# A change to a kernel

A Trainium2 kernel in Tile. Each change is traced through the code before it is run; then its result is given, and at the end why.

## The inputs

The reference program's inputs, by name, type and shape:

~~~text
x: float32 [4, 1024, 256]
ctx_1024: float32 [4, 154, 256]
L0_attn_norm_w: float32 [256]
L0_attn_in_proj_w: float32 [256, 1024]
L0_attn_A_proj_w: float32 [512, 512]
L0_attn_A_proj_b: float32 [512]
L0_attn_A_base: float32 [16]
L0_attn_B_proj_w: float32 [512, 16]
L0_attn_C_proj_w: float32 [512, 16]
L0_attn_D: float32 [512]
L0_attn_out_proj_w: float32 [512, 256]
L0_xattn_Wq: float32 [256, 256]
L0_xattn_bq: float32 [256]
L0_xattn_Wk: float32 [256, 256]
L0_xattn_bk: float32 [256]
L0_xattn_Wv: float32 [256, 256]
L0_xattn_bv: float32 [256]
L0_xattn_Wo: float32 [256, 256]
L0_xattn_bo: float32 [256]
L0_ffn_ln1_g: float32 [256]
L0_ffn_ln1_b: float32 [256]
L0_ffn_ln2_g: float32 [256]
L0_ffn_ln2_b: float32 [256]
L0_ffn_Wq: float32 [256, 256]
L0_ffn_bq: float32 [256]
L0_ffn_Wk: float32 [256, 256]
L0_ffn_bk: float32 [256]
L0_ffn_Wv: float32 [256, 256]
L0_ffn_bv: float32 [256]
L0_ffn_Wo: float32 [256, 256]
L0_ffn_bo: float32 [256]
L0_ffn_Wr: float32 [256, 8]
L0_ffn_br: float32 [8]
L0_ffn_e_w1: float32 [8, 256, 1024]
L0_ffn_e_b1: float32 [8, 1024]
L0_ffn_e_w2: float32 [8, 1024, 256]
L0_ffn_e_b2: float32 [8, 256]
~~~

## The kernel

This version passes the check below. Parts that the changes do not touch are left out, as marked.

~~~python
from contextlib import ExitStack
import concourse.bass as bass
import concourse.tile as tile
from concourse import mybir
from concourse._compat import with_exitstack
from concourse.masks import make_causal_mask, make_identity
F32 = mybir.dt.float32
BF16 = mybir.dt.bfloat16
AF = mybir.ActivationFunctionType
ALU = mybir.AluOpType
AX = mybir.AxisListType
PSUM = bass.MemoryType.PSUM
P = 128
B, T, D = 4, 1024, 256
NT = B * T // P
TB = T // P
DIN, NS = 512, 16
LC, LV = 16, 4
S = 154
SK = S // 2
H, HD = 16, 16
# ... lines 22 to 28 stand in the diff
MASK = -1e30
BLK = 512
NJ = BLK // P
NC = BLK // LC
NTOK = B * T
XW = 260
TOPK = 2
MB = 256
# ... lines 37 to 42 left out
def decoder_layer(ctx: ExitStack, tc: tile.TileContext, out: bass.AP, a: dict):
# ... lines 44 to 46 left out
    const = ctx.enter_context(tc.tile_pool(name="const", bufs=1))
    small = ctx.enter_context(tc.tile_pool(name="small", bufs=2))
    xs = const.tile([P, NT, D], F32, name="xs")
    for b in range(B):
        nc.sync.dma_start(out=xs[:, b * TB : (b + 1) * TB, :], in_=xf[:, b * TB : (b + 1) * TB, :])
    ident = const.tile([P, P], F32, name="ident")
# ... lines 53 to 74 left out
    free = const.tile([P, E], F32, name="free")
# ... lines 76 to 78 left out
    dram = ctx.enter_context(tc.tile_pool(name="dram", bufs=1, space=bass.MemoryType.DRAM))
    routed = dram.tile([E * NTOK, XW], F32, name="routed")
# ... lines 81 to 88 left out
    with tc.tile_pool(name="fill", bufs=1) as fp:
# ... lines 90 to 93 left out
    def rstd(out_, var, eps):
        nc.vector.tensor_scalar(out_, var, eps, None, ALU.add)
        return nc.gpsimd.tensor_tensor(out_, out_, minus_half[:, : out_.shape[1]], ALU.pow)
    def stats(src, n, tag):
        mv = small.tile([P, n, 2], F32, tag=f"mv_{tag}", name=f"mv_{tag}")
        for j in range(n):
            st = small.tile([P, 6], F32, tag="bnst", name="bnst", bufs=4)
            nc.vector.bn_stats(st, src[:, j, :])
            nc.vector.bn_aggr(mv[:, j, :], st)
        return mv
    def norm(dst, src, n, tag):
        mv = stats(src, n, tag)
        r = small.tile([P, n], F32, tag=f"r_{tag}", name=f"r_{tag}")
        rstd(r, mv[:, :, 1], EPS_LN)
        for j in range(n):
            nc.vector.tensor_scalar(
                dst[:, j, :], src[:, j, :], mv[:, j, 0:1], r[:, j : j + 1], ALU.subtract, ALU.mult
            )
    def merge(*lists):
        at = [((i + 0.5) / len(x), k, i) for k, x in enumerate(lists) for i in range(len(x))]
        for _, k, i in sorted(at):
# ... lines 115 to 126 left out
    with ExitStack() as ss:
        wp = ss.enter_context(tc.tile_pool(name="s_w", bufs=1))
# ... lines 129 to 131 left out
        pp = ss.enter_context(tc.tile_pool(name="s_prep", bufs=2))
        sp = ss.enter_context(tc.tile_pool(name="s_scan", bufs=1))
        ps_p = ss.enter_context(tc.tile_pool(name="s_psp", bufs=4, space=PSUM))
        ps_t = ss.enter_context(tc.tile_pool(name="s_pst", bufs=2, space=PSUM))
        ps_z = ss.enter_context(tc.tile_pool(name="s_psz", bufs=1, space=PSUM))
        def wload(name, shape, src):
            t = wp.tile(shape, F32, name=name)
            nc.scalar.dma_start(out=t, in_=src)
            return t
# ... lines 141 to 163 left out
        for _ in range(4):
# ... lines 165 to 184 left out
        back = wp.tile([P, 8, LC], F32, name="back")
        for x in range(LC):
            nc.vector.tensor_scalar(back[:, :, x], mine, powers[1][:, LC - 1 - x : LC - x], None, ALU.mult)
        ps = ps_t.tile([P, BLK], F32, tag="tp", name="ps_until")
# ... lines 189 to 221 left out
                ms = small.tile([P, NJ], F32, tag="ms", name="ms")
# ... lines 223 to 230 left out
            def turned(k):
                tp = ps_p.tile([P, BLK], F32, tag="pp", name="tp")
                for j in range(NJ):
                    nc.tensor.transpose(tp[:, j * P : (j + 1) * P], u[:, j, k * P : (k + 1) * P], ident)
                nc.scalar.mul(
                    xnT[:, k, :].rearrange("p (a k f) -> p k a f", a=4, f=4),
                    tp.rearrange("p (k a f) -> p k a f", a=4, f=4), nw[:, k : k + 1],
                )
# ... lines 239 to 272 left out
            def spread(t, tab, ps):
                nc.vector.tensor_mul(
                    t.rearrange("p (a k f) -> p a k f", a=4, f=4), ps.rearrange("p (a k f) -> p a k f", a=4, f=4),
                    tab.rearrange("p (a o f) -> p a o f", a=4, o=1).to_broadcast([P, 4, NC, 4]),
                )
# ... lines 278 to 318 left out
                ps = ps_t.tile([P, BLK], F32, tag="tp", name="ps_bt")
# ... lines 320 to 330 left out
                tp = ps_t.tile([P, BLK], F32, tag="tp", name="tp_" + name)
                for c in range(4):
                    nc.tensor.transpose(tp[:, c * P : (c + 1) * P], v(c), ident)
                t = sp.tile([P, BLK], F32, tag="turned", name=name, bufs=8)
# ... lines 335 to 465 left out
        ready, jobs = prepare(0)
        for job in jobs:
            job()
        for blk in range(nblk):
# ... lines 470 to 474 left out
    top = ctx.enter_context(tc.tile_pool(name="top", bufs=1))
    gate = top.tile([P, NT, E], F32, name="gate")
    gsel = top.tile([P, NT, TOPK], F32, name="gsel")
    nsel = top.tile([P, NT], F32, name="nsel")
    g2 = top.tile([P, 2], F32, name="ln2_g")
    nc.sync.dma_start(out=g2, in_=a["L0_ffn_ln2_g"].rearrange("(k p) -> p k", p=P))
    b2 = top.tile([P, 2], F32, name="ln2_b")
# ... lines 482 to 487 left out
    with ExitStack() as ss:
        cp = ss.enter_context(tc.tile_pool(name="a_const", bufs=1))
        ap_ = ss.enter_context(tc.tile_pool(name="a_work", bufs=2))
# ... lines 491 to 493 left out
        ss.enter_context(tc.manual_schedule(engines={mybir.EngineType.PE}))
        def mm_tile(name):
# ... lines 496 to 505 stand in the diff
            nc.gpsimd.memset(vss[i], 1.0)
# ... lines 507 to 520 stand in the diff
            return ap_.tile(shape, F32, tag="late", name=name, bufs=3)
        def lazy(pool, shape, name):
            got = []
            def get():
                if not got:
                    got.append(pool(shape, name))
                return got[0]
            return get
        class Weights:
            def __init__(self, name):
                def square(n):
                    w = cp.tile([P, 2, D], F32, tag=n, name=f"{name}_{n}")
                    nc.sync.dma_start(out=w, in_=a[f"{name}_{n}"].rearrange("(k p) n -> p k n", p=P))
                    return w
                def column(n):
                    v = cp.tile([P, 2], F32, tag=n, name=f"{name}_{n}")
                    nc.sync.dma_start(out=v, in_=a[f"{name}_{n}"].rearrange("(k p) -> p k", p=P))
                    return v
                def row(n):
                    w = cp.tile([P, D], F32, tag=n, name=f"{name}_{n}")
                    nc.sync.dma_start(out=w, in_=a[f"{name}_{n}"].partition_broadcast(P))
                    return w
                self.q, self.k, self.v, self.o = square("Wq"), square("Wk"), square("Wv"), square("Wo")
                self.bq, self.bk, self.bv, self.bo = column("bq"), column("bk"), row("bv"), row("bo")
        def transposed(dst, src, n, k, scale=None, bias=None):
            ps = mm_tile("tp")
            for j in range(n):
                nc.tensor.transpose(ps[:, j * P : (j + 1) * P], src[:, j, k * P : (k + 1) * P], ident)
            if scale is None:
                nc.scalar.copy(dst[:, k, :], ps[:, : n * P])
            else:
# ... lines 552 to 564 stand in the diff
                )
        def values(dst, w, xT, n):
            ps = mm_tile("vals")
# ... lines 568 to 573 left out
            nc.vector.tensor_add(
                dst[:n, :, : H * HV].rearrange("p i (h x) -> p i h x", x=HV)[:, :, :, :HD],
# ... lines 576 to 586 stand in the diff
                for j in range(j0, j0 + 2):
                    for i in range(2):
                        r = slice((2 * pair + i) * HP, (2 * pair + i + 1) * HP)
                        nc.tensor.matmul(
                            ps[:, i, (j - j0) * n : (j - j0 + 1) * n], qT[r, j * P : (j + 1) * P], kT[r, c, :n],
# ... lines 592 to 598 stand in the diff
                n = n_all[j]
                s1 = min(n, s0 + BLK)
                ps = ps_s.tile([P, 2, BLK], F32, tag="sc", name="ps_max")
                for i in range(2):
                    r = slice((2 * pair + i) * HP, (2 * pair + i + 1) * HP)
                    nc.tensor.matmul(
                        ps[:, i, : s1 - s0], qT[r, j * P : (j + 1) * P], kT[r, c, s0:s1], start=True, stop=True
                    )
# ... lines 607 to 622 stand in the diff
                        jobs.append(lambda j0=j0, pair=pair: few(j0, pair))
            else:
                parts = [(min(n - s0, BLK), j, s0) for j, n in enumerate(n_all) for s0 in range(0, n, BLK)]
                for _, j, s0 in sorted(parts, key=lambda x: (-x[0], x[1])):
                    for pair in (0, 1):
                        jobs.append(lambda j=j, s0=s0, pair=pair: many(j, s0, pair))
            return jobs, put
# ... lines 630 to 636 stand in the diff
                nc.tensor.matmul(
                    o[0][g * HP : (g + 1) * HP, off:],
                    vs[:n, kt, (4 * c + g) * HV : (4 * c + g) * HV + HP],
# ... lines 640 to 652 stand in the diff
                cut = diag is not None and kt >= diag
                if pair == 0:
                    waiting.append((unit, kt, n, off, []))
# ... lines 656 to 662 stand in the diff
                    x = pt[:n, :, off : off + P]
                    nc.gpsimd.affine_select(
                        out=x, in_=x, compare_op=ALU.is_ge, fill=0.0, base=0,
                        pattern=[[0, 2], [1, P]], channel_multiplier=-1,
# ... lines 667 to 686 stand in the diff
                for i in range(2):
                    t = slice((j + i) * P, (j + i + 1) * P)
                    for k in range(2):
# ... lines 690 to 697 stand in the diff
            return t
        g1, b1 = (
            wload(n, [P, 2], a[f"L0_ffn_{n}"].rearrange("(k p) -> p k", p=P)) for n in ("ln1_g", "ln1_b")
# ... lines 701 to 715 stand in the diff
            kT = turn("k", kTs)
            vs = turn("v", vss)
            cx = lazy(lambda shape, name: ap_.tile(shape, F32, tag="cx", name=name, bufs=1), [SK, 2, D], "cx")
            def do(f, **kw):
# ... lines 720 to 728 stand in the diff
                ps = mm_tile("cxT")
                for k in range(2):
                    for i in range(2):
                        nc.tensor.transpose(
# ... lines 733 to 771 stand in the diff
            tl = slice(blk * NJ, (blk + 1) * NJ)
            us = [lazy(late, [P, NJ, XW], f"row{i}") for i in range(TOPK)]
            hb = lazy(late, [P, 2, BLK], "hb")
            sel = small.tile([P, NJ, E], BF16, tag="sel", name="sel")
# ... lines 776 to 789 stand in the diff
                    for k in range(2):
                        nc.tensor.matmul(
                            ps[:, j * E : (j + 1) * E], hb()[:, k, j * P : (j + 1) * P], wr[:, k, :],
# ... lines 793 to 803 left out
                nc.vector.tensor_tensor(sel, lg, best[:, :, 1:2].to_broadcast([P, NJ, E]), ALU.is_ge)
                kept = small.tile([P, NJ, E], F32, tag="kept", name="kept")
                nc.vector.tensor_mul(kept, ex, sel)
                total = small.tile([P, NJ, 1], F32, tag="total", name="total")
# ... lines 808 to 825 stand in the diff
                nc.tensor.matmul(
# ... lines 827 to 833 left out
                off = small.tile([P, NJ, E], F32, tag="off", name="off")
                nc.vector.tensor_scalar(off, sel, -BIG, BIG, ALU.mult, ALU.add)
                for i in range(TOPK):
                    at = small.tile([P, NJ, E], F32, tag=f"at{i}", name=f"at{i}")
# ... lines 838 to 847 left out
                    for j in range(NJ):
                        scatter(
                            nc.gpsimd.indirect_dma_start(
                                out=routed, out_offset=bass.IndirectOffsetOnAxis(ap=place_i[:, j : j + 1], axis=0),
                                in_=us[i]()[:, j, :], in_offset=None,
                                bounds_check=E * NTOK - 1, oob_is_err=False,
# ... lines 854 to 867 stand in the diff
            def do(f, **kw):
# ... lines 869 to 926 stand in the diff
        search = [(u, job) for u, ((jobs, _), _) in enumerate(units) for job in jobs]
        begins = [0]
# ... lines 929 to 939 stand in the diff
                return job.mm
            return None
        def fill(left):
# ... lines 943 to 968 stand in the diff
            while found[0] < min(upto, len(search)):
                u, job = search[found[0]]
                if u in firsts:
# ... lines 972 to 979 stand in the diff
        for u, (_, weigh_jobs) in enumerate(units):
            if u in firsts:
# ... lines 982 to 999 stand in the diff
            job.do()
    def expert_block(w1, w2, bias, hT, n, mp, ps_1):
        mid = mp.tile([P, FF // P, n], F32, tag="mid", name="mid")
# ... lines 1003 to 1011 left out
    with ExitStack() as ss:
        rp = ss.enter_context(tc.tile_pool(name="r_tab", bufs=1))
# ... lines 1014 to 1018 left out
        with tc.tile_pool(name="r_ps", bufs=1, space=PSUM) as rps:
# ... lines 1020 to 1030 left out
        begun = rp.tile([P, E, NTOK // MB], F32, name="begun")
# ... lines 1032 to 1060 left out
        with tc.If(many == 0) as branch:
            with ExitStack() as sb:
                wp = sb.enter_context(tc.tile_pool(name="e_w", bufs=2))
                mp = sb.enter_context(tc.tile_pool(name="e_mid", bufs=2))
# ... lines 1065 to 1076 stand in the diff
                                in_=y[:, j, :], in_offset=None,
                                bounds_check=TOPK * NTOK - 1, oob_is_err=False,
                            ),
                            "parts",
                        )
                before = None
                sb.enter_context(tc.manual_schedule(engines={mybir.EngineType.SP}))
                for n in range(NB):
                    e = nc.sync.value_load(tab[0:1, 0, n : n + 1], min_val=0, max_val=E - 1)
                    s0 = nc.sync.value_load(tab[0:1, 1, n : n + 1], min_val=0, max_val=E * NTOK - MB)
                    xr = mp.tile([P, MJ, XW], F32, tag="xr", name="xr")
                    nc.sync.dma_start(out=xr, in_=routed[bass.ds(s0, MB), :].rearrange("(j p) w -> p j w", p=P))
                    w1 = wp.tile([P, 2, FF], F32, tag="w1", name="w1")
                    nc.sync.dma_start(out=w1, in_=a["L0_ffn_e_w1"][bass.ds(e, 1)].rearrange("e (k p) f -> p (e k) f", p=P))
                    w2 = wp.tile([P, FF // P, D], F32, tag="w2", name="w2")
# ... lines 1092 to 1097 stand in the diff
                    for k in range(2):
                        ps = ps_t.tile([P, MB], F32, tag="tp", name="tp")
                        for j in range(MJ):
                            nc.tensor.transpose(ps[:, j * P : (j + 1) * P], xr[:, j, k * P : (k + 1) * P], ident)
                        nc.vector.tensor_scalar(hT[:, k, :], ps, g2[:, k : k + 1], b2[:, k : k + 1], ALU.mult, ALU.add)
# ... lines 1103 to 1109 stand in the diff
                    z = mp.tile([P, TOPK, 2, D], F32, tag="z", name="z", bufs=4)
                    for i in range(TOPK):
# ... lines 1112 to 1118 left out
        with branch.Else():
            with ExitStack() as sb:
                wp = sb.enter_context(tc.tile_pool(name="d_w", bufs=1))
                mp = sb.enter_context(tc.tile_pool(name="d_mid", bufs=2))
# ... lines 1123 to 1135 left out
                for e in range(E):
                    w1 = wp.tile([P, 2, FF], F32, tag="w1", name="w1")
                    nc.sync.dma_start(out=w1, in_=a["L0_ffn_e_w1"][e].rearrange("(k p) f -> p k f", p=P))
                    w2 = wp.tile([P, FF // P, D], F32, tag="w2", name="w2")
# ... lines 1140 to 1154 stand in the diff
    import concourse.bacc as _bacc
    import numpy as _np
# ... lines 1157 to 1163 left out
    shape, dtype = _OUT
# ... lines 1165 to 1169 left out
~~~

## The check

Each version is built for the chip and then run in the instruction-level simulator with its race detector on. The run must end, and the outputs must be finite and agree with the reference within bounds. A version can fail by a data race, a semaphore race, a deadlock, NaN or inf, wrong values, a read of memory that it has not written, or a refusal by the build. The simulator fills memory that was never written with NaN and refuses most reads of bytes that still belong to an earlier tile. Tile gives a tile its slot at its first write; tiles of one tag take their slots in the order in which the code first writes them, while other ready work may be reordered; a deadlock over slots is found when the kernel is built.

## Change 1, to the kernel above

~~~diff
--- before.py
+++ after.py
@@ -22,7 +22,8 @@
 HP = 32
 HV = HD + 1
 WV = (H - 1) * HV + HP
-LEAD = 3
+LEAD = 5
+NQ = 12
 NCH = H * HP // P
 E, FF = 8, 1024
 EPS_LN, EPS_RMS = 1e-5, 1e-6
@@ -496,10 +497,9 @@
             return ps_m.tile([P, BLK], F32, tag="mm", name=name)
         def heads(v, i):
             return v[:, : H * i].rearrange("p (h i) -> p h i", i=i)[:, :, :HD]
-        mpads = [cp.tile([P, NJ, 4, HP], F32, name=f"mpad{i}") for i in range(2)]
-        for m in mpads:
-            nc.gpsimd.memset(m, 0.0)
-        qas = [cp.tile([P, BLK], F32, name=f"qa{i}") for i in range(12)]
+        qas = [cp.tile([P, BLK], F32, name=f"qa{i}") for i in range(NQ)]
+        none = cp.tile([4, BLK], F32, name="none")
+        nc.gpsimd.memset(none, 0.0)
         kTs = [cp.tile([P, NCH, T], F32, name=f"kT{i}") for i in range(2)]
         vss = [cp.tile([P, TB, WV], F32, name=f"vs{i}") for i in range(2)]
         def begun(i):
@@ -507,14 +507,14 @@
             for c in range(NCH):
                 nc.vector.memset(kTs[i][:, c, :], 0.0)
                 nc.vector.tensor_scalar(kTs[i][:, c, :], kTs[i][:, c, :], one16, None, ALU.add)
-            for q in qas[8 * i : 8 * i + 8]:
+            for q in qas[8 * i : (8, NQ)[i]]:
                 nc.gpsimd.memset(q, 0.0)
-        turns = {"m": 0, "v": 0, "k": 0, "q": 0}
+        turns = {"v": 0, "k": 0, "q": 0}
         def turn(which, of_):
             turns[which] += 1
             return of_[(turns[which] - 1) % len(of_)]
         def early(shape, name):
-            return ap_.tile(shape, F32, tag="early", name=name, bufs=1)
+            return ap_.tile(shape, F32, tag="early", name=name, bufs=2)
         def turned_over(shape, name):
             return ap_.tile(shape, F32, tag="turned", name=name, bufs=1)
         def late(shape, name):
@@ -552,13 +552,16 @@
                 nc.vector.tensor_scalar(
                     dst[:, k, :], ps[:, : n * P], scale[:, k : k + 1], bias[:, k : k + 1], ALU.mult, ALU.add
                 )
-        def project(dst, w, b, xT, c2):
+        def project(dst, w, b, xT, c2, empty=False):
             n = xT.shape[2]
             ps = mm_tile("proj")
             for k in range(2):
                 nc.tensor.matmul(ps[:, :n], w[:, k, c2 * P : (c2 + 1) * P], xT[:, k, :], start=k == 0, stop=k == 1)
             t = ap_.tile([P, BLK], F32, tag="close", name="close", bufs=2)
             nc.scalar.activation(t[:, :n], ps[:, :n], AF.Identity, bias=b[:, c2 : c2 + 1])
+            if empty:
+                for c in (2 * c2, 2 * c2 + 1):
+                    nc.sync.dma_start(out=dst(c)[HD::HP, :], in_=none)
             for h in range(8):
                 nc.sync.dma_start(
                     out=dst(2 * c2 + h // 4)[h % 4 * HP : h % 4 * HP + HD, :], in_=t[h * HD : (h + 1) * HD, :n]
@@ -576,11 +579,11 @@
                 ps[:n, :].rearrange("p (i h x) -> p i h x", i=2, x=HD),
                 w.bv[:n, :].rearrange("p (h x) -> p h x", x=HD).unsqueeze(1).to_broadcast([n, 2, H, HD]),
             )
-        def largest(qT, kT, c, keys, diag, shifted):
-            m = turn("m", mpads)
+        def largest(qT, kT, c, keys, diag):
+            m = small.tile([P, 4, NJ], F32, tag="m", name="m", bufs=4)
             n_all = [sum(x for _, x in keys) if diag is None else (diag + j + 1) * P for j in range(NJ)]
             jobs = []
-            twice = small.tile([P, NJ, 4], F32, tag="twice", name="twice") if max(n_all) > BLK else None
+            twice = small.tile([P, 4, NJ], F32, tag="twice", name="twice", bufs=4) if max(n_all) > BLK else None
             def few(j0, pair):
                 n = n_all[j0]
                 ps = ps_s.tile([P, 2, BLK], F32, tag="sc", name="ps_max")
@@ -592,7 +595,7 @@
                             start=True, stop=True,
                         )
                 nc.vector.tensor_reduce(
-                    m[:, j0 : j0 + 2, 2 * pair : 2 * pair + 2, HD].rearrange("p j i -> p i j"),
+                    m[:, 2 * pair : 2 * pair + 2, j0 : j0 + 2],
                     ps[:, :, : 2 * n].rearrange("p i (j n) -> p i j n", n=n), AX.X, ALU.max, negate=True,
                 )
             def many(j, s0, pair):
@@ -607,16 +610,17 @@
                 if s1 == n:
                     x = ps[:, :, s1 - s0 - P : s1 - s0]
                     nc.vector.tensor_add(x, x, mask_qk.unsqueeze(1).to_broadcast([P, 2, P]))
-                to = twice[:, j, 2 * pair : 2 * pair + 2] if s0 else m[:, j, 2 * pair : 2 * pair + 2, HD]
+                to = (twice if s0 else m)[:, 2 * pair : 2 * pair + 2, j]
                 nc.vector.tensor_reduce(to, ps[:, :, : s1 - s0], AX.X, ALU.max, negate=True)
             def put():
                 if twice is not None:
-                    nc.vector.tensor_tensor(m[:, :, :, HD], m[:, :, :, HD], twice, ALU.min)
+                    nc.vector.tensor_tensor(m, m, twice, ALU.min)
                 tp = mm_tile("shift")
+                nc.tensor.transpose(tp[: 4 * NJ, :P], m.rearrange("p g j -> p (g j)"), ident)
+                ms = small.tile([4 * NJ, P], F32, tag="ms_t", name="ms_t")
+                nc.vector.tensor_copy(ms, tp[: 4 * NJ, :P])
                 for j in range(NJ):
-                    nc.tensor.transpose(tp[:, j * P : (j + 1) * P], m[:, j].rearrange("p g i -> p (g i)"), ident)
-                shifted.append(ap_.tile([P, BLK], F32, tag="qs", name="qs", bufs=2))
-                nc.vector.tensor_add(shifted[0], qT, tp)
+                    nc.sync.dma_start(out=qT[HD::HP, j * P : (j + 1) * P], in_=ms[j::NJ, :])
             if diag is None:
                 for j0 in range(0, NJ, 2):
                     for pair in (0, 1):
@@ -630,7 +634,7 @@
         waiting, ahead, behind = [], [], []
         def weigh():
             unit, kt, n, off, pts = waiting.pop(0)
-            vs, c, last, oT, o, after = unit
+            vs, c, last, taken, o, after = unit
             if kt == 0:
                 o.append(ps_o.tile([P, BLK], F32, tag="o", name="ps_o"))
             for g in range(4):
@@ -640,13 +644,17 @@
                     pts[g // 2][:n, g % 2, off:], start=kt == 0, stop=kt == last,
                 )
             if kt == last:
-                while len(behind) and behind[0].soon and c % NCH == 1:
-                    behind.pop(0).do()
-                nc.scalar.copy(oT[c], o[0])
+                pk, sums = taken
+                t = ap_.tile([P, BLK], F32, tag="oT", name="oT", bufs=2)
+                nc.scalar.copy(t, o[0])
+                for g in range(4):
+                    to = (4 * (c % 2) + g) * HD
+                    nc.sync.dma_start(out=pk()[to : to + HD, c // 2, :], in_=t[g * HP : g * HP + HD, :])
+                nc.sync.dma_start(out=sums[4 * c : 4 * c + 4, :], in_=t[HD::HP, :])
                 behind.extend(after)
-        def weighing(shifted, kT, vs, c, keys, diag, oT, after):
+        def weighing(qT, kT, vs, c, keys, diag, taken, after):
             used = [x for x in range(len(keys)) if diag is None or x < diag + NJ]
-            unit = (vs, c, used[-1], oT, [], after)
+            unit = (vs, c, used[-1], taken, [], after)
             def logits(kt, pair):
                 k0, n = keys[kt]
                 off = 0 if diag is None else max(0, kt - diag) * P
@@ -656,7 +664,7 @@
                 ps = ps_s.tile([P, 2, BLK], F32, tag="sc", name="ps_exp")
                 for i in range(2):
                     r = slice((2 * pair + i) * HP, (2 * pair + i + 1) * HP)
-                    nc.tensor.matmul(ps[:n, i, off:], kT[r, c, k0 : k0 + n], shifted[0][r, off:], start=True, stop=True)
+                    nc.tensor.matmul(ps[:n, i, off:], kT[r, c, k0 : k0 + n], qT[r, off:], start=True, stop=True)
                 pt = ap_.tile([P, 2, BLK], F32, tag="pt", name="pt", bufs=5)
                 nc.scalar.activation(pt[:n, :, off:], ps[:n, :, off:], AF.Exp, scale=HD**-0.5)
                 if cut:
@@ -667,20 +675,34 @@
                     )
                 waiting[-1][4].append(pt)
             return [lambda kt=kt, pair=pair: logits(kt, pair) for kt in used for pair in range(2)]
-        def joined(oT, res):
-            on = lazy(late, [P, NJ, D], "on")
-            def back(j):
-                tp = mm_tile("back")
-                for c in range(NCH):
-                    nc.tensor.transpose(tp[:, c * P : (c + 1) * P], oT[c][:, j * P : (j + 1) * P], ident)
-                th = tp.rearrange("p (h i) -> p h i", i=HP)
-                rec = small.tile([P, H, 1], F32, tag="rec", name="rec")
-                nc.vector.reciprocal(rec, th[:, :, HD : HD + 1])
-                nc.vector.tensor_mul(
-                    on()[:, j, :].rearrange("p (h i) -> p h i", i=HD), th[:, :, :HD], rec.to_broadcast([P, H, HD])
-                )
-            jobs = [Job(lambda j=j: back(j), lag=2 if j == 0 else 1, soon=True) for j in range(NJ)]
-            return jobs + [Job(lambda k=k: transposed(res(), on(), NJ, k), lag=2 - k) for k in range(2)]
+        def taking(blk):
+            return lazy(lambda shape, name: ap_.tile(shape, F32, tag="pk", name=name, bufs=2), [P, 2, BLK], "pk"), dram.tile(
+                [H, BLK], F32, name=f"sums{blk}"
+            )
+        def divided(taken, blk):
+            pk, sums = taken
+            over = dram.tile([H, BLK], F32, name=f"over{blk}")
+            few_ = lazy(lambda shape, name: small.tile(shape, F32, tag="few", name=name), [P, H * BLK // P], "few")
+            rb = lazy(late, [P, 2, BLK], "rb")
+            def flat(d):
+                return d.rearrange("h (a q) -> (h a) q", q=H * BLK // P)
+            def inverse():
+                nc.vector.reciprocal(few_(), few_())
+                nc.sync.dma_start(out=flat(over), in_=few_())
+            def spread(c2):
+                nc.sync.dma_start(
+                    out=rb()[:, c2, :],
+                    in_=over[8 * c2 : 8 * c2 + 8, :].unsqueeze(1).to_broadcast([8, HD, BLK]),
+                )
+            def times(c2):
+                nc.vector.tensor_mul(pk()[:, c2, :], pk()[:, c2, :], rb()[:, c2, :])
+            return [
+                Job(lambda: nc.sync.dma_start(out=few_(), in_=flat(sums)), lag=2, mm=False),
+                Job(inverse, lag=2, mm=False),
+                Job(lambda: (spread(0), spread(1)), lag=2, mm=False),
+                Job(lambda: times(0), lag=2, mm=False),
+                Job(lambda: times(1), lag=1, mm=False),
+            ]
         def outputs(w, res, to):
             def two(j):
                 ps = mm_tile("wo")
@@ -690,8 +712,8 @@
                         nc.tensor.matmul(
                             ps[:, i * D : (i + 1) * D], res()[:, k, t], w().o[:, k, :], start=k == 0, stop=k == 1
                         )
-                nc.vector.tensor_add(to[:, j : j + 2, :], to[:, j : j + 2, :], ps.rearrange("p (i d) -> p i d", i=2))
-            return [Job(lambda j=j: two(j), lag=2 if j == 0 else 1) for j in range(0, NJ, 2)]
+                nc.vector.tensor_add(to()[:, j : j + 2, :], to()[:, j : j + 2, :], ps.rearrange("p (i d) -> p i d", i=2))
+            return [Job(lambda j=j: two(j)) for j in range(0, NJ, 2)]
         def wload(name, shape, src):
             t = cp.tile(shape, F32, name=name)
             nc.sync.dma_start(out=t, in_=src)
@@ -701,15 +723,52 @@
         )
         wr = wload("Wr", [P, 2, E], a["L0_ffn_Wr"].rearrange("(k p) e -> p k e", p=P))
         br = wload("br", [P, E], a["L0_ffn_br"].partition_broadcast(P))
-        eb2 = wload("e_b2", [E, D], a["L0_ffn_e_b2"])
         held = {}
-        routed_blocks = []
+        reached = {"context": 0, "routed": 0, "units": 0, "norms": 0, "used": 0}
+        def reach(what):
+            reached[what] += 1
+        def at(what, n):
+            return lambda: reached[what] >= n
+        def q_free(c):
+            n = turns["q"] + c
+            return lambda: reached["units"] >= n + 2 - NQ
         class Job:
-            def __init__(self, do, lag=1, mm=True, soon=False, block=-1):
-                self.do, self.lag, self.mm, self.soon, self.block = do, lag, mm, soon, block
+            def __init__(self, do, lag=1, mm=True, ready=None):
+                self.do, self.lag, self.mm, self.ready = do, lag, mm, ready or (lambda: True)
         class Group:
             def __init__(self):
-                self.before, self.units = [], []
+                self.norms, self.before, self.units = [], [], []
+        def norming(src, to, tag, twice=None, ready=None):
+            got = lazy(lambda shape, name: small.tile(shape, F32, tag=f"mv_{tag}", name=name), [P, NJ, 2], f"mv_{tag}")
+            rs = [
+                lazy(lambda shape, name, i=i: small.tile(shape, F32, tag=f"r{i}_{tag}", name=name), [P, NJ], f"r{i}_{tag}")
+                for i in range(3)
+            ]
+            def stats(j0):
+                for j in range(j0, j0 + 2):
+                    st = small.tile([P, 6], F32, tag="bnst", name="bnst", bufs=4)
+                    nc.vector.bn_stats(st, src()[:, j, :])
+                    nc.vector.bn_aggr(got()[:, j, :], st)
+            def roots():
+                stats(2)
+                var = got()[:, :, 1]
+                rstd(rs[0](), var, EPS_LN)
+                if twice:
+                    nc.vector.tensor_mul(var, var, rs[0]())
+                    nc.vector.tensor_mul(var, var, rs[0]())
+                    rstd(rs[1](), var, EPS_LN)
+                    nc.vector.tensor_mul(rs[2](), rs[0](), rs[1]())
+            def scaled(dst, r_, j0):
+                for j in range(j0, j0 + 2):
+                    nc.vector.tensor_scalar(
+                        dst()[:, j, :], src()[:, j, :], got()[:, j, 0:1], r_()[:, j : j + 1], ALU.subtract, ALU.mult
+                    )
+            jobs = [Job(lambda: stats(0), mm=False, ready=ready), Job(roots, mm=False)]
+            jobs.append(Job(lambda: scaled(to, rs[2 if twice else 0], 0), lag=3 if twice else 2, mm=False))
+            jobs.append(Job(lambda: scaled(to, rs[2 if twice else 0], 2), mm=False))
+            if twice:
+                jobs += [Job(lambda j=j: scaled(twice, rs[0], j), mm=False) for j in (0, 2)]
+            return jobs
         def context(b):
             grp = Group()
             cxT = lazy(turned_over, [P, 2, S], "cxT")
@@ -720,9 +779,8 @@
                 grp.before.append(Job(f, **kw))
             if b == 0:
                 do(lambda: held.update(x=Weights("L0_xattn")), mm=False)
-                do(lambda: begun(0), mm=False)
-            if b == 1:
-                do(lambda: begun(1), mm=False)
+            if b < 2:
+                do(lambda: begun(b), mm=False)
             def load():
                 nc.sync.dma_start(out=cx(), in_=a["ctx_1024"][b].rearrange("(c p) d -> p c d", p=SK))
             def turned():
@@ -733,39 +791,43 @@
                             ps[:, k * S + i * SK : k * S + (i + 1) * SK], cx()[:, i, k * P : (k + 1) * P], ident[:SK, :SK]
                         )
                 nc.scalar.copy(cxT(), ps[:, : 2 * S].rearrange("p (k s) -> p k s", k=2))
-            def begin(u, xb):
-                norm(u(), xb, NJ, "x")
-                nc.gpsimd.tensor_add(xb, xb, held["x"].bo.unsqueeze(1).to_broadcast([P, NJ, D]))
             do(load, mm=False)
-            us = [lazy(early, [P, NJ, D], "u") for _ in range(T // BLK)]
-            xbs = [xs[:, (b * (T // BLK) + half) * NJ : (b * (T // BLK) + half + 1) * NJ, :] for half in range(T // BLK)]
-            do(lambda: begin(us[0], xbs[0]), mm=False)
-            do(turned, lag=3 if b else 1)
+            do(turned, lag=2)
             for c2 in range(2):
                 do(lambda c2=c2: project(lambda c: kT[:, c, :S], held["x"].k, held["x"].bk, cxT(), c2), lag=2 - c2)
             do(lambda: values(vs[:, :2, :], held["x"], cxT(), SK))
             for half in range(T // BLK):
-                xb, u = xbs[half], us[half]
+                blk = b * (T // BLK) + half
+                xb = xs[:, blk * NJ : (blk + 1) * NJ, :]
+                u = lazy(early, [P, NJ, D], "u")
                 uT = lazy(turned_over, [P, 2, BLK], "uT")
+                grp.norms += norming(lambda xb=xb: xb, u, "x", ready=at("used", blk - 1))
+                grp.norms.append(
+                    Job(
+                        lambda xb=xb: nc.gpsimd.tensor_add(xb, xb, held["x"].bo.unsqueeze(1).to_broadcast([P, NJ, D])),
+                        mm=False,
+                    )
+                )
+                grp.norms.append(Job(lambda: reach("norms"), lag=0, mm=False))
+                for k in range(2):
+                    do(lambda u=u, uT=uT, k=k: transposed(uT(), u(), NJ, k), ready=at("norms", blk + 1))
+                do(lambda: reach("used"), lag=0, mm=False)
+                free = [q_free(2 * c2) for c2 in range(2)]
                 qTs = [turn("q", qas) for _ in range(NCH)]
-                oT = [ap_.tile([P, BLK], F32, tag="oT", name="oT", bufs=5) for _ in range(NCH)]
-                res = lazy(late, [P, 2, BLK], "res")
-                if half:
-                    do(lambda u=u, xb=xb: begin(u, xb), mm=False)
-                for k in range(2):
-                    do(lambda u=u, uT=uT, k=k: transposed(uT(), u(), NJ, k), lag=3 if half and not k else 1)
                 for c2 in range(2):
                     do(
-                        lambda uT=uT, qTs=qTs, c2=c2: project(lambda c: qTs[c], held["x"].q, held["x"].bq, uT(), c2),
+                        lambda uT=uT, qTs=qTs, c2=c2: project(lambda c: qTs[c], held["x"].q, held["x"].bq, uT(), c2, True),
                         lag=2 - c2,
-                    )
-                after = joined(oT, res) + outputs(lambda: held["x"], res, xb)
+                        ready=free[c2],
+                    )
+                taken = taking(blk)
+                after = divided(taken, blk) + outputs(lambda: held["x"], taken[0], lambda xb=xb: xb)
+                after.append(Job(lambda: reach("context"), lag=0, mm=False))
                 keys = [(0, SK), (SK, SK)]
                 for c in range(NCH):
-                    shifted = []
                     grp.units.append((
-                        largest(qTs[c], kT, c, keys, None, shifted),
-                        weighing(shifted, kT, vs, c, keys, None, oT, after if c == NCH - 1 else []),
+                        largest(qTs[c], kT, c, keys, None),
+                        weighing(qTs[c], kT, vs, c, keys, None, taken, after if c == NCH - 1 else []),
                     ))
             return grp
         def route(blk, xb, vb):
@@ -776,14 +838,12 @@
             jobs = []
             def rows():
                 u = us[0]()
-                norm(u[:, :, :D], vb, NJ, "h2")
                 nc.sync.dma_start(out=plain.rearrange("(n p) d -> p n d", p=P)[:, tl, :], in_=u[:, :, :D])
                 nc.gpsimd.tensor_copy(us[1]()[:, :, :D], u[:, :, :D])
                 for i in range(TOPK):
                     nc.gpsimd.memset(us[i]()[:, :, D:], 0.0)
                     nc.gpsimd.tensor_scalar(us[i]()[:, :, D], tok[:, tl], float(i * NTOK), None, ALU.add)
             lg = small.tile([P, NJ, E], F32, tag="lg", name="lg")
-            gTs = [lazy(lambda shape, name: ap_.tile(shape, F32, tag="gT", name=name, bufs=1), [E, 2 * P], "gT") for _ in range(0, NJ, 2)]
             def choose():
                 ps = mm_tile("router")
                 for j in range(NJ):
@@ -808,18 +868,6 @@
                 nc.vector.tensor_reduce(total[:, :, 0], kept, AX.X, ALU.add)
                 nc.vector.reciprocal(total, total)
                 nc.vector.tensor_mul(gate[:, tl, :], kept, total.to_broadcast([P, NJ, E]))
-            def turned(j, gT):
-                tp = mm_tile("gateT")
-                for i in range(2):
-                    nc.tensor.transpose(tp[:E, i * P : (i + 1) * P], gate[:, blk * NJ + j + i, :], ident)
-                nc.scalar.copy(gT(), tp[:E, : 2 * P])
-            def biases(j, gT):
-                ps = mm_tile("bias2")
-                for i in range(2):
-                    nc.tensor.matmul(
-                        ps[:, i * D : (i + 1) * D], gT()[:, i * P : (i + 1) * P], eb2, start=True, stop=True
-                    )
-                nc.vector.tensor_add(xb[:, j : j + 2, :], xb[:, j : j + 2, :], ps.rearrange("p (i d) -> p i d", i=2))
             def places():
                 ps = mm_tile("ranks")
                 nc.tensor.matmul(ps[:, : NJ * E], below, sel.rearrange("p j e -> p (j e)"), start=True, stop=True)
@@ -854,14 +902,12 @@
                             ),
                             "routed",
                         )
+            jobs += norming(vb, lambda: us[0]()[:, :, :D], "h2")
+            for k in range(2):
+                jobs.append(Job(lambda k=k: transposed(hb(), us[0](), NJ, k, g2, b2)))
             jobs.append(Job(rows, mm=False))
-            for k in range(2):
-                jobs.append(Job(lambda k=k: transposed(hb(), us[0](), NJ, k, g2, b2), lag=1 if k else 3))
             jobs.append(Job(choose, lag=2))
             jobs.append(Job(places, lag=2))
-            for j in range(0, NJ, 2):
-                jobs.append(Job(lambda j=j: turned(j, gTs[j // 2]), lag=1 if j else 2))
-                jobs.append(Job(lambda j=j: biases(j, gTs[j // 2]), lag=2))
             return jobs
         def sequence(b):
             grp = Group()
@@ -869,58 +915,65 @@
                 grp.before.append(Job(f, **kw))
             if b == 0:
                 do(lambda: held.update(f=Weights("L0_ffn")), mm=False)
-            v = [ap_.tile([P, NJ, D], F32, tag="v", name="v", bufs=4) for _ in range(T // BLK)]
             kT = turn("k", kTs)
             vs = turn("v", vss)
-            qTs = []
-            us = [lazy(early, [P, NJ, D], "u") for _ in range(T // BLK)]
-            def begin(half):
+            halves = []
+            for half in range(T // BLK):
                 blk = b * (T // BLK) + half
-                vb = v[half]
-                norm(vb, xs[:, blk * NJ : (blk + 1) * NJ, :], NJ, "v")
-                norm(us[half](), vb, NJ, "h")
-                nc.gpsimd.tensor_add(vb, vb, held["f"].bo.unsqueeze(1).to_broadcast([P, NJ, D]))
-            do(lambda: begin(0), mm=False, block=(b - 2) * (T // BLK))
-            for half in range(T // BLK):
-                u = us[half]
+                xb = xs[:, blk * NJ : (blk + 1) * NJ, :]
+                v = lazy(lambda shape, name: ap_.tile(shape, F32, tag="v", name=name, bufs=4), [P, NJ, D], "v")
+                u = lazy(early, [P, NJ, D], "u")
                 hT = lazy(turned_over, [P, 2, BLK], "hT")
-                qs = [turn("q", qas) for _ in range(NCH)]
-                qTs.append(qs)
+                order = len(xs_blocks) + blk
+                def ready(blk=blk, order=order):
+                    return "f" in held and reached["context"] > blk and reached["routed"] > blk - 4 and reached["used"] >= order - 1
+                grp.norms += norming(lambda xb=xb: xb, u, "v", twice=v, ready=ready)
+                grp.norms.append(
+                    Job(
+                        lambda v=v: nc.gpsimd.tensor_add(v(), v(), held["f"].bo.unsqueeze(1).to_broadcast([P, NJ, D])),
+                        mm=False,
+                    )
+                )
+                grp.norms.append(Job(lambda: reach("norms"), lag=0, mm=False))
                 for k in range(2):
-                    do(lambda u=u, hT=hT, k=k: transposed(hT(), u(), NJ, k, g1, b1), lag=1 if k or half else 4)
-                if half == 0:
-                    do(lambda: begin(1), mm=False, block=(b - 2) * (T // BLK) + 1)
+                    do(lambda u=u, hT=hT, k=k: transposed(hT(), u(), NJ, k, g1, b1), ready=at("norms", order + 1))
+                do(lambda: reach("used"), lag=0, mm=False)
+                free = [q_free(2 * c2) for c2 in range(2)]
+                qTs = [turn("q", qas) for _ in range(NCH)]
+                halves.append((v, qTs))
                 to = slice(half * BLK, (half + 1) * BLK)
                 for c2 in range(2):
                     do(
                         lambda to=to, hT=hT, c2=c2: project(lambda c: kT[:, c, to], held["f"].k, held["f"].bk, hT(), c2),
                         lag=2 - c2,
                     )
-                    do(lambda qs=qs, hT=hT, c2=c2: project(lambda c: qs[c], held["f"].q, held["f"].bq, hT(), c2))
                 for j in range(0, NJ, 2):
                     do(
                         lambda half=half, hT=hT, j=j: values(
                             vs[:, half * NJ + j : half * NJ + j + 2, :], held["f"], hT()[:, :, j * P : (j + 2) * P], P
                         )
                     )
-            for half in range(T // BLK):
+                for c2 in range(2):
+                    do(
+                        lambda qTs=qTs, hT=hT, c2=c2: project(lambda c: qTs[c], held["f"].q, held["f"].bq, hT(), c2, True),
+                        ready=free[c2],
+                    )
+            for half, (v, qTs) in enumerate(halves):
                 blk = b * (T // BLK) + half
                 xb = xs[:, blk * NJ : (blk + 1) * NJ, :]
-                vb = v[half]
-                oT = [ap_.tile([P, BLK], F32, tag="oT", name="oT", bufs=5) for _ in range(NCH)]
-                res = lazy(late, [P, 2, BLK], "res")
-                after = joined(oT, res) + outputs(lambda: held["f"], res, vb)
-                after.append(Job(lambda xb=xb, vb=vb: nc.gpsimd.tensor_add(xb, xb, vb), mm=False))
-                after += route(blk, xb, vb)
-                after.append(Job(lambda: routed_blocks.append(blk), mm=False))
+                taken = taking(len(xs_blocks) + blk)
+                after = divided(taken, len(xs_blocks) + blk) + outputs(lambda: held["f"], taken[0], v)
+                after.append(Job(lambda xb=xb, v=v: nc.gpsimd.tensor_add(xb, xb, v()), mm=False))
+                after += route(blk, xb, v)
+                after.append(Job(lambda: reach("routed"), lag=0, mm=False))
                 keys = [(x * P, P) for x in range(TB)]
                 for c in range(NCH):
-                    shifted = []
                     grp.units.append((
-                        largest(qTs[half][c], kT, c, keys, half * NJ, shifted),
-                        weighing(shifted, kT, vs, c, keys, half * NJ, oT, after if c == NCH - 1 else []),
+                        largest(qTs[c], kT, c, keys, half * NJ),
+                        weighing(qTs[c], kT, vs, c, keys, half * NJ, taken, after if c == NCH - 1 else []),
                     ))
             return grp
+        xs_blocks = range(B * T // BLK)
         groups = [context(b) for b in range(B)] + [sequence(b) for b in range(B)]
         units = [u for g in groups for u in g.units]
         firsts = [sum(len(g.units) for g in groups[:k]) for k in range(len(groups))]
@@ -929,11 +982,10 @@
         for (jobs, _), _ in units:
             begins.append(begins[-1] + len(jobs))
         found, put, now = [0], [0], [0]
-        last = {id(ahead): 0, id(behind): 0}
-        def may(job):
-            return len(routed_blocks) > job.block
+        norms = [job for g in groups for job in g.norms]
+        last = {id(ahead): 0, id(behind): 0, id(norms): 0}
         def take(queue, mm):
-            if queue and now[0] - last[id(queue)] >= queue[0].lag and (mm or not queue[0].mm) and may(queue[0]):
+            if queue and now[0] - last[id(queue)] >= queue[0].lag and (mm or not queue[0].mm) and queue[0].ready():
                 job = queue.pop(0)
                 job.do()
                 last[id(queue)] = now[0]
@@ -943,26 +995,18 @@
             mm = True
             while True:
                 need = sum(max(1, x.lag) for x in ahead)
-                urgent = need + 2 >= left and not (behind and behind[0].soon)
-                order = (ahead, behind) if urgent else (behind, ahead)
                 done = None
-                for queue in order:
+                for queue in (ahead, behind) if need + 6 >= left else (behind, ahead):
                     done = take(queue, mm)
                     if done is not None:
                         break
                 if done is None:
                     return
                 mm = mm and not done
-        def put_until(u):
-            some = put[0] <= u
-            while put[0] <= u:
-                units[put[0]][0][1]()
-                put[0] += 1
-            return some
         def all_ahead():
             while ahead:
-                while not may(ahead[0]):
-                    behind.pop(0).do()
+                while not ahead[0].ready():
+                    (norms if norms and norms[0].ready() else behind).pop(0).do()
                 ahead.pop(0).do()
         def find(upto):
             some = False
@@ -972,8 +1016,10 @@
                     all_ahead()
                 job()
                 found[0] += 1
-                if put[0] < len(units) and begins[put[0] + 1] + 2 <= found[0]:
-                    some = put_until(put[0]) or some
+                if min(begins[put[0] + 1] + 2, len(search)) <= found[0]:
+                    units[put[0]][0][1]()
+                    put[0] += 1
+                    some = True
             return some
         ahead += groups[0].before
         find(begins[1] + LEAD)
@@ -982,18 +1028,19 @@
                 g = firsts.index(u) + 1
                 ahead += groups[g].before if g < len(groups) else []
                 limit = (firsts + [len(units) + 1])[g] - 1
-            put_until(u)
             n, near, far = len(weigh_jobs), begins[min(u + 1, len(units))], begins[min(u + 2, len(units))]
             for k, job in enumerate(weigh_jobs):
                 job()
                 now[0] += 1
                 some = find(near - (near - far) * (k + 1) // n + LEAD)
+                take(norms, False)
                 left = n - k + sum(len(units[x][1]) for x in range(u + 1, limit)) - LEAD
                 if not some:
                     fill(left)
                 if k % 2 and len(waiting) > 1:
                     weigh()
                     fill(left)
+            reach("units")
         while waiting:
             weigh()
         for job in behind:
@@ -1065,12 +1112,12 @@
                 ps_t = sb.enter_context(tc.tile_pool(name="e_pst", bufs=2, space=PSUM))
                 ps_1 = sb.enter_context(tc.tile_pool(name="e_ps1", bufs=3, space=PSUM))
                 ps_2 = sb.enter_context(tc.tile_pool(name="e_ps2", bufs=2, space=PSUM))
-                def results(mid, w2, to):
+                def results(mid, w2, to, last):
                     y = mp.tile([P, MJ, D], F32, tag="y", name="y")
                     for j in range(MJ):
                         ps = ps_2.tile([P, D], F32, tag="ps2", name="ps2")
                         second(ps, mid, w2, j)
-                        nc.vector.tensor_copy(y[:, j, :], ps)
+                        nc.vector.tensor_add(y[:, j, :], ps, last)
                         scatter(
                             nc.gpsimd.indirect_dma_start(
                                 out=parts, out_offset=bass.IndirectOffsetOnAxis(ap=to[:, j : j + 1], axis=0),
@@ -1092,6 +1139,8 @@
                     nc.sync.dma_start(out=w2, in_=a["L0_ffn_e_w2"][bass.ds(e, 1)].rearrange("e (f p) d -> p (e f) d", p=P))
                     bias = wp.tile([P, FF // P], F32, tag="bias", name="bias")
                     nc.sync.dma_start(out=bias, in_=b1s[bass.ds(e, 1)].rearrange("e p f -> p (e f)"))
+                    last = wp.tile([P, D], F32, tag="last", name="last")
+                    nc.sync.dma_start(out=last, in_=a["L0_ffn_e_b2"][bass.ds(e, 1)].rearrange("e d -> (e d)").partition_broadcast(P))
                     to = mp.tile([P, MJ], I32, tag="to", name="to")
                     nc.vector.tensor_copy(to, xr[:, :, D])
                     hT = mp.tile([P, 2, MB], F32, tag="hT", name="hT")
@@ -1103,7 +1152,7 @@
                     mid = expert_block(w1, w2, bias, hT, MB, mp, ps_1)
                     if before is not None:
                         results(*before)
-                    before = (mid, w2, to)
+                    before = (mid, w2, to, last)
                 results(*before)
                 pv = parts.rearrange("(i n p) d -> p i n d", p=P, i=TOPK)
                 for t in range(0, NT, 2):
@@ -1140,15 +1189,18 @@
                     nc.sync.dma_start(out=w2, in_=a["L0_ffn_e_w2"][e].rearrange("(f p) d -> p f d", p=P))
                     bias = wp.tile([P, FF // P], F32, tag="bias", name="bias")
                     nc.sync.dma_start(out=bias, in_=b1s[e])
+                    last = wp.tile([P, D], F32, tag="last", name="last")
+                    nc.sync.dma_start(out=last, in_=a["L0_ffn_e_b2"][e].partition_broadcast(P))
                     for blk in range(NTOK // BLK):
                         mid = expert_block(w1, w2, bias, h2T[:, :, blk * BLK : (blk + 1) * BLK], BLK, mp, ps_1)
                         for j in range(NJ):
                             t = blk * NJ + j
                             ps = ps_2.tile([P, D], F32, tag="ps2", name="ps2")
                             second(ps, mid, w2, j)
-                            nc.vector.scalar_tensor_tensor(
-                                xs[:, t, :], ps, gate[:, t, e : e + 1], xs[:, t, :], ALU.mult, ALU.add
-                            )
+                            for y in (ps, last):
+                                nc.vector.scalar_tensor_tensor(
+                                    xs[:, t, :], y, gate[:, t, e : e + 1], xs[:, t, :], ALU.mult, ALU.add
+                                )
                 nc.sync.dma_start(out=of, in_=xs)
 _OUT = ((B, T, D), "float32")
 def kernel(**inputs):
~~~

### Trace

1. The hunks, in order.
- `LEAD` 3 to 5, `NQ = 12`.
- `mpads` go; `qas` keeps 12 tiles; new `none` [4, 512], zeroed.
- `begun` slices `qas` by `NQ`; tag "early" gets bufs=2.
- `project(empty=True)` DMAs `none` into `dst(c)[HD::HP, :]`.
- `largest`: `m` and `twice` become [P, 4, NJ] tiles of `small`, bufs=4; `put` transposes `m`, copies to `ms`, DMAs `ms[j::NJ, :]` into `qT[HD::HP, ...]`.
- `weigh` copies `o[0]` to "oT" (bufs=2), DMAs rows to "pk" and DRAM `sums`; `logits` reads `qT`.
- `joined` becomes `taking` and `divided`: DRAM `sums`, `over`, tags "few", "pk", "late" (`rb`).
- `eb2`, `gT` go; `reached` counters, `norming`, a `norms` queue.
- `context`, `route`, `sequence` and the scheduler are rewritten; `put_until` goes.
- Both expert branches add a bias tile `last`.

2. `begun`: i=0 gives `qas[0:8]`, i=1 gives `qas[8:12]`, so all 12 are zeroed. Context 1 runs `begun(1)` before its projections onto tiles 8..11 and 0..3. `begun(b)` binds the parameter of `context`, one per call.

3. Do the shift rows land right? `HD::HP` on 128 partitions gives 16, 48, 80, 112. `m.rearrange("p g j -> p (g j)")` has column 4g+j, so `ms` partition 4g+j holds head g, token tile j. `ms[j::NJ, :]` is partitions j, j+4, j+8, j+12, that is g=0..3, written to rows 16+32g, columns j·128. A reused `qa` tile has these rows zeroed by `none` before the max matmuls read `qT[r, ...]`. The partition step stands in dim 0 of a DMA. The Trainium skill, "DMA: Bandwidth & Descriptors", warns of partition steps in non-leading dims only; whether the builder takes a stepped dim 0 it does not say, so this stays open.

4. Is `m` fully written before `put`? Context: `few(0|2, pair 0|1)` covers g 0..3, j 0..3. Sequence half 0: diag 0, n_all 128, 256, 384, 512, max not above 512, `twice` is None. Half 1: diag 4, n_all 640, 768, 896, 1024; every j has s0=0 and s0=512, so `m` and `twice` are both full before `ALU.min`.

5. Does `put(u)` precede the weigh jobs of u without `put_until`? The first `find(begins[1] + 5)` passes `begins[1] + 2`, so put 0 is issued. At the last k of unit u, upto = near − (near − far) + 5 = begins[u+2] + 5, and `put(u+1)` fires at begins[u+2] + 2. Units hold 4, 8 or 16 jobs, so one put per job keeps up. There are 64 units; the last put fires at found == len(search), and the loop ends before `begins[65]` is indexed.

6. Can a `qa` tile be overwritten while its old unit still has jobs to trace? Turn n serves unit n, and its old owner is n − 12. `q_free(2*c2)` guards tiles n and n+1 with `units >= n + 2 - 12`, meaning units up to n+1−12 have traced all `logits`. The guard matches. Can it stall `all_ahead`? A group at F holds F..F+7; the last guard is n=F+6, needing units ≥ F−4. `all_ahead` fires when found reaches begins[F], during unit F−2 or the end of F−3. At the end of F−3, `reach("units")` stands at F−3 ≥ F−4, so it is met.

7. Can the `norms` guards exhaust `behind`? In context the first norm job needs used ≥ blk−1; when `ahead` waits on norms ≥ blk+1, used is blk. For sequence 0, blk 0 and 1 need context > 1, long passed. Sequence 3, blk 7 needs context > 7 and routed > 3; block 3 ends at unit 47, and its `after` joins `behind` during unit 48, before `all_ahead` near unit 53. `"f" in held` is set by the first job in `ahead`, which is always ready. The add of `held["x"].bo` follows after group 0's `Weights`.

8. Slots of "early" (2): block blk writes `u` once used ≥ blk−1, so both transposes of blk−2 are traced. Slots of "v" (4): blk writes once routed > blk−4, so every reader of v of blk−4 is traced. "m" (4): at most units u+1 and u+2 are live, with first writes in unit order.

9. Slots of "pk" (2): pk of block n is last read by `two(2)` in `after`, and pk of n+2 is first written at c=0 of that block. Between lie four units. A context unit has 4 steps, so about 16 to 20 steps. The lags up to `two(2)` sum to 2+2+2+2+1+1+1 = 11. `ahead` may take priority, but `fill` falls through to `behind` when `ahead` is not due, and only the two `two` jobs need the `mm` turn. For sequence blocks the lags of all `after` sum to about 24, against units of 8 steps (half 0) or 16 steps (half 1), so 32 or more per block. At the change from context to sequence steps lengthen. The margin in context is the thin one; the printed lines leave it positive.

10. Slots of "late" (3): order of first writes per block is rb, row0, hb, row1, since `transposed` now precedes `rows`. row1 takes rb's slot, released after `times(1)`. The next rb takes hb's slot, released after `choose`, earlier in the same queue. No cycle forms.

11. Division. Head 4c+g goes to row (4(c%2)+g)·16 of chunk c//2: c=3, g=3 gives row 112, chunk 1, feature 240, head 15. `sums[4c:4c+4]` takes rows 16+32g, the ones-column sums. `flat` gives [128, 64], matching `few`. `spread(c2)` repeats heads 8c2..8c2+7 sixteen times onto 128 partitions; a source may repeat. The write and read of each DRAM tile are tile accesses that Tile orders; `after` is queued only after c=3 has written.

12. `norming` with `twice`: v = (x−μ)·r0 has mean 0 and variance var·r0², so u = (x−μ)·r0·r1 equals the old double norm. `var` is scaled in place, the mean column untouched. `xb` for sequence is read after context > blk. In `route` the norm of `v` follows `outputs` in queue order, and `transposed` reads only columns below 256 of row0, written by `scaled`.

13. Expert bias: `y = ps + last` is later weighted by the gate, equal to the removed gate·`eb2` product; the weighting lines are left out. `last` has 2 slots and `results(*before)` reads n−1 before n+1 writes. `tensor_add` has one PSUM input. The `Else` branch adds gate·`last` per expert.

14. Space in the attention pools, KiB per partition: removed mpads 4, qs 4, gT 1, eb2 1, three oT slots 6, total 16. Added `none` 2, early 4, pk 8, small tags about 2, total about 16. The change is small and the total cannot be formed.

15. No fault follows from the printed lines. The riskiest new accesses are the partition-stepped DMAs `qT[HD::HP, ...]` and `ms[j::NJ, :]`, whose indices step 3 confirms and whose reuse `ready=free[c2]` closes; a refusal by the build, or a slot cycle on "pk", remains possible. The forecast is that the version passes.

Verdict before the run: it passes the check (chance of passing: 62 in 100).

### Result

The version passed the check.

## Why change 1 passed

A near version produced NaN or inf:

~~~text
NonfiniteError: dt.float32@ps_exp_14727_set:[[1024, 128], [1, 1024]]_acted has 10 nonfinite elements, 0.00762939453125%
~~~

From that version to this one:

~~~diff
--- before.py
+++ after.py
@@ -663,5 +663,4 @@
                     waiting.append((unit, kt, n, off, []))
                 ps = ps_s.tile([P, 2, BLK], F32, tag="sc", name="ps_exp")
-                print("LOG E", now[0], reached["units"], kt, pair, ps.name if hasattr(ps,"name") else ps)
                 for i in range(2):
                     r = slice((2 * pair + i) * HP, (2 * pair + i + 1) * HP)
@@ -989,5 +988,4 @@
             if queue and now[0] - last[id(queue)] >= queue[0].lag and (mm or not queue[0].mm) and queue[0].ready():
                 job = queue.pop(0)
-                print('LOG', now[0], 'ahead' if queue is ahead else 'behind', len(ahead), len(behind), job.do.__code__.co_firstlineno, nc.next_id() if hasattr(nc,'next_id') else '')
                 job.do()
                 last[id(queue)] = now[0]
@@ -1010,5 +1008,5 @@
                 while not ahead[0].ready():
                     (norms if norms and norms[0].ready() else behind).pop(0).do()
-                print('LOG flush ahead',now[0],len(ahead)); ahead.pop(0).do()
+                ahead.pop(0).do()
         def find(upto):
             some = False
@@ -1019,5 +1017,5 @@
                 job()
                 found[0] += 1
-                if put[0] < len(units) and begins[put[0] + 1] + 2 <= found[0]:
+                if min(begins[put[0] + 1] + 2, len(search)) <= found[0]:
                     units[put[0]][0][1]()
                     put[0] += 1
~~~

Each unit's `put` must be traced before its `logits`, because `put` writes the negated row maximum into `qT[HD::HP, ...]`. The earlier kernel guaranteed this with `put_until(u)`, which the change removes. The only remaining trigger is in `find`: `if min(begins[put[0] + 1] + 2, len(search)) <= found[0]`.

There are 64 units, and `begins[64]` equals `len(search)`, the highest value `found[0]` reaches. The `min` lets the last unit's `put` fire on the final search job. The rule comes from the code.

The near version tested `begins[put[0] + 1] + 2 <= found[0]`. For unit 63 that asks for `len(search) + 2`, so its `put` is never traced. Its shift rows keep the zeros copied from `none` by `project(..., True)`, so `AF.Exp` receives logits with no maximum subtracted and overflows where they are large.

The message fits this. It reports 10 nonfinite elements in the activation on `ps_exp_14727`, and 10 of 128 × 1024 is the printed 0.00762939453125%. It does not name the unit; apart from the removed prints, the two versions differ only in whether the `put` of unit 63 is traced. The pass is a simulator result; a chip was not run.

The trace in hindsight. Step 5 decided it: "the last put fires at found == len(search)" is the line the near version lacked.

Step 7, "`all_ahead` near unit 53": it fires in unit 54 at k=11, where upto is begins[55] + 17, past begins[56].

Step 8, "at most units u+1 and u+2 are live": at the last k of context units 0 to 29 upto is begins[u+3] + 1, so `m` of u+3 is written; still two at a time in trace order.

The result settles step 3's doubt for the build and simulator (a stepped dim 0 on a chip: not run) and step 9's margin on "pk". Step 13 rested on left-out weighting lines.

To carry over. When a change removes a catch-up call such as `put_until(u)` and leaves only a trigger at a counter plus an offset, evaluate the trigger for the last unit and check that the counter can reach it.
